# A change to a kernel

A Trainium2 kernel in Tile for eight cores. Each change is traced through the code before it is run; then its result is given, and at the end why.

## The inputs

From the reference program:

~~~python
kernel_name = 'mk_conv_preact_d4_conv_nchw16_r4_77368a'
~~~

The reference program's inputs, by name, type and shape, before any split over the cores:

~~~text
x: bfloat16 [8, 16, 128, 128]
L0_conv_w_experts: bfloat16 [3, 16, 16, 3, 3]
L0_conv_bias: bfloat16 [16]
L0_conv_fc_w: bfloat16 [3, 16]
L0_conv_fc_b: bfloat16 [3]
L1_conv_weight: bfloat16 [16, 1, 3, 3]
L3_conv_w1: bfloat16 [64, 128]
L3_conv_w2: bfloat16 [64, 64]
L3_conv_w3: bfloat16 [64, 64]
L3_conv_w4: bfloat16 [64, 64]
L3_conv_w5: bfloat16 [64, 64]
~~~

## The kernel

This version passes the check below.

~~~python
from contextlib import ExitStack
import numpy as np
import concourse.bass as bass
from concourse import mybir
from concourse.libnrt import PhysicalAddress, get_dma_mask_from_physical, logical_to_physical_core_id
from concourse.mybir import AluOpType as A, ActivationFunctionType as F
BF = mybir.dt.bfloat16
F32 = mybir.dt.float32
WP = 132
def input_shard_spec():
    return {"x": (("core_a", "core_b", "hbm"), None, None, None)}
def _bf16(a):
    return np.ascontiguousarray(a.astype(mybir.dt.np(BF)))
def _consts():
    p = np.arange(128)
    j, c = p // 16, p % 16
    same_c = (c[:, None] == c[None, :]).astype(np.float32)
    gm = ((c[:, None] // 2) == (c[None, :] // 2)).astype(np.float32) / 16.0
    dj = j[:, None] - j[None, :]
    ident = np.eye(128, dtype=np.float32)
    pz = np.arange(96)
    tz, cz, gz = pz // 48, (pz % 48) // 3, pz % 3
    ph = np.zeros((128, 96), np.float32)
    ph[cz, pz] = 1.0
    mk = np.zeros((128, 3, 8), np.float32)
    for dy in range(3):
        for jp in range(8):
            mk[:, dy, jp] = (j == jp + dy - 1)
    dc = (c[:, None] == np.arange(16)[None, :]).astype(np.float32)
    mh = np.zeros((128, 128), np.float32)
    mh[pz, np.where(tz == 1, 7, 0) * 16 + cz] = 1.0
    sel = np.zeros((128, 16), np.float32)
    row = np.arange(64)
    sel[row, (row // 32) * 8 + row % 8] = 1.0
    gs = (p[:, None] // 8 == np.arange(16)[None, :]).astype(np.float32)
    biga = np.concatenate([ident, gm, ph, same_c], 1)
    big = np.concatenate([mh, same_c * (dj >= 0), same_c * (dj <= 0), mk.reshape(128, 24), dc, sel, gs], 1)
    rd = np.zeros((16, 8, 128), np.float32)
    rb = np.zeros((16, 8, 128), np.float32)
    rh = np.zeros((16, 6, 96), np.float32)
    for d in range(8):
        rd[c, d, p] = (j == d)
        rb[c, d, p] = np.abs(j - d) <= 1
    for t in range(2):
        for g in range(3):
            rh[cz, 3 * t + g, pz] = (tz == t) & (gz == g)
    small = np.concatenate([rd.reshape(16, -1), rh.reshape(16, -1), rb.reshape(16, -1)], 1)
    h = np.arange(128)
    cnt1 = np.minimum(h + 8, 127) - np.maximum(h - 8, 0) + 1
    hh = 8 * np.arange(16)[None, :] + j[:, None]
    cnt = cnt1[hh][:, :, None] * cnt1[None, None, :] / 289.0 - 1.0
    return dict(biga=_bf16(biga), big=_bf16(big), small=_bf16(small), cnt=_bf16(cnt.reshape(128, 2048)))
def _flat(t):
    return t.rearrange("p a b -> p (a b)")
def _shift3(ap, off, n):
    f = _flat(ap)
    return bass.AP(f.tensor, f.offset + off, [list(f.ap[0]), [1, 3], [1, n]])
def kernel(tc, ins, outs):
    nc = tc.nc
    POOLQ = (3,)
    order = (
        "P00 V000 P40 V001 V400 P50 V401 M00D1 E001 M40D1 P10 V50D E401 P30 V100 V101 M50D1 M10D1 E501 P41 "
        "V30D E101 P01 M30D1 P20 V41A V01D E301 M41D1 P51 M01G1 V20D E411 P11 V51A M20D1 P42 V11D P31 E201 "
        "M51D1 P21 M11G1 V31D V42A P70 E511 M42D1 V21D E421 P52 M31G1 V700 P60 E012 M21D1 V52D P12 V701 V60D "
        "M52G1 E211 P02 V12D E311 P32 V02A M60D2 P43 V32D M12G1 E521 P22 M02D1 E602 P53 V43D P61 V53D M32G1 "
        "V22A P71 V61D E022 P13 M22G1 V71D E321 P03 E432 V13D M61D2 F20 E221 V03D P33 E612 O20 P23 V33D P62 "
        "E032 V23D F00 V62A P72 O00 E232 M62D1 V72D F10 E621 M72D1 P63 O10 E721 P73 V63D V73A E631 F30 E731 "
        "F40 O30 O40 "
    )
    cdata = _consts()
    K = {k: nc.inline_tensor(v, name="k_" + k) for k, v in cdata.items()}
    out = outs[0]
    xi = ins["x"][0]
    V, S, T, G, Q = nc.vector, nc.scalar, nc.tensor, nc.gpsimd, nc.sync
    with (
        tc.sbuf_pool(name="cst", bufs=1) as cp,
        tc.sbuf_pool(name="act", bufs=1) as ap,
        tc.sbuf_pool(name="sm", bufs=1) as sp,
        tc.sbuf_pool(name="mlp", bufs=3) as mp,
        tc.manual_schedule(),
        ExitStack() as late,
        ExitStack() as front,
    ):
        def cst(name, shape, dt=BF):
            return cp.tile(shape, dt, name="c_" + name)
        def small(name, n=1, dt=F32):
            return sp.tile([128, n], dt, name=name)
        XR = ap.tile([128, 16, 128], BF, name="XR")
        X0 = ap.tile([128, 16, WP], BF, name="X0")
        ZS = ap.tile([32, 16, WP], BF, name="ZS")
        ZX = ap.tile([96, 16, WP], BF, name="ZX")
        E0 = cst("e0", [16, 3, 16, 9])
        CA = cst("ca", [128, cdata["biga"].shape[1]])
        C16 = cst("c16", [16, cdata["small"].shape[1]])
        CB = cst("cb", [128, cdata["big"].shape[1]])
        SW = cst("sw", [16, 13])
        fcb = cst("fcb", [128, 3])
        w1n = cst("w1n", [64, 128])
        WN = [cst(f"wn{l}", [64, 2, 64]) for l in (2, 3, 4)]
        w5n = cst("w5n", [64, 2, 64])
        CNT = cst("cnt", [128, 16, 128])
        Q.dma_start(out=XR[:], in_=xi.rearrange("c (r j) w -> j c r w", j=8))
        w_e = ins["L0_conv_w_experts"]
        Q.dma_start(out=E0[:], in_=w_e[:, :, :, :, :].rearrange("n o c a b -> c n o (a b)"))
        Q.dma_start(out=C16[:], in_=K["small"][:, :])
        Q.dma_start(out=CA[:], in_=K["biga"][:, :])
        warm = small("warm", 2)
        V.memset(warm[:], 0.0)
        S.activation(warm[:, 0:1], warm[:, 1:2], F.Exp)
        xr = xi.rearrange("c (r j) w -> c r j w", j=8)
        Q.dma_start(out=CB[:], in_=K["big"][:, :])
        G.dma_start(out=SW[:, 0:3], in_=ins["L0_conv_fc_w"][:, :].rearrange("n c -> c n"))
        G.dma_start(out=SW[:, 3:4], in_=ins["L0_conv_bias"][:, None])
        G.dma_start(out=SW[:, 4:13], in_=ins["L1_conv_weight"][:, :, :, :].rearrange("c one a b -> c (one a b)"))
        G.dma_start(out=fcb[:], in_=ins["L0_conv_fc_b"][None, :].broadcast_to([128, 3]))
        G.dma_start(out=ZS[0:16, 1:16, 2:130], in_=xr[:, 0:15, 7, :])
        G.dma_start(out=ZS[16:32, 0:15, 2:130], in_=xr[:, 1:16, 0, :])
        G.dma_start(out=ZS[0:16, 0:1, 2:130], in_=xi[:, 1:2, :])
        G.dma_start(out=ZS[16:32, 15:16, 2:130], in_=xi[:, 126:127, :])
        Q.dma_start(out=w1n[:], in_=ins["L3_conv_w1"][:, :])
        for wn, l in zip(WN, (2, 3, 4)):
            Q.dma_start(out=wn[:], in_=ins[f"L3_conv_w{l}"][:, :].unsqueeze(1).broadcast_to([64, 2, 64]))
        Q.dma_start(out=w5n[:], in_=ins["L3_conv_w5"][:, :].unsqueeze(1).broadcast_to([64, 2, 64]))
        Q.dma_start(out=CNT[:], in_=K["cnt"][:, :].rearrange("p (r w) -> p r w", r=16))
        def cut(t, pos, n):
            pos[0] += n
            return t[:, pos[0] - n:pos[0]]
        pa_, pb_ = [0], [0]
        ID, gmb, phb, SC = cut(CA, pa_, 128), cut(CA, pa_, 128), cut(CA, pa_, 96), cut(CA, pa_, 128)
        MHL, VP, VN = cut(CB, pb_, 128), cut(CB, pb_, 128), cut(CB, pb_, 128)
        MK = cut(CB, pb_, 24).rearrange("p (a b) -> p a b", a=3)
        DC, SEL, GS = cut(CB, pb_, 16), cut(CB, pb_, 16), cut(CB, pb_, 16)
        VB = (VP, SC, VN)
        RD = C16[:, 0:1024].rearrange("c (d p) -> c d p", d=8)
        RH = C16[:, 1024:1600].rearrange("c (d p) -> c d p", d=6)
        RB = C16[:, 1600:2624].rearrange("c (d p) -> c d p", d=8)
        HZ = cst("hz", [128, 640])
        V.memset(HZ[:], 0.0)
        mhalf = small("mhalf", 2)
        V.memset(mhalf[:, 0:1], -0.5)
        V.memset(mhalf[:, 1:2], 0.5)
        one = small("one")
        V.memset(one[:], 1.0)
        ones = cst("ones", [128, 128], F32)
        V.memset(ones[:], 1.0)
        onec = cst("onec", [128, 1])
        V.memset(onec[:], 1.0)
        EPS = small("EPS", 2)
        V.memset(EPS[:, 0:1], 0.0)
        V.memset(EPS[:, 1:2], 1e-5)
        Y = ap.tile([128, 16, WP], BF, name="Y")
        ZY = ap.tile([96, 16, WP], BF, name="ZY")
        X1 = ap.tile([128, 16, 128], BF, name="X1")
        X2 = ap.tile([128, 18, 144], BF, name="X2")
        H = ap.tile([128, 18, 128], BF, name="H")
        XN = ap.tile([128, 16, WP], BF, name="XN")
        H3 = ap.tile([128, 18, 128], BF, name="H3")
        WH0 = cst("wh0", [96, 8, 16])
        WF = cst("wf", [128, 2, 5, 128], F32)
        WS = cst("ws", [128, 2, 5, 128])
        W5 = cst("w5", [128, 2, 32])
        V.memset(ZS[:, :, 0:2], 0.0)
        V.memset(ZS[:, :, 130:132], 0.0)
        V.memset(WH0[:], 0.0)
        V.memset(Y[:, :, 0:2], 0.0)
        V.memset(Y[:, :, 130:132], 0.0)
        V.memset(ZY[:], 0.0)
        V.memset(X2[:, :, 0:8], 0.0)
        V.memset(X2[:, :, 136:144], 0.0)
        V.memset(X2[:, 0:18:17, 8:136], 0.0)
        V.memset(H[:, 0:18:17, :], 0.0)
        V.memset(XN[:, :, 0:2], 0.0)
        V.memset(XN[:, :, 130:132], 0.0)
        V.memset(WF[:, :, 4, :], 0.0)
        V.memset(W5[:], 0.0)
        W45 = cst("w45", [128, 2, 2, 64])
        V.memset(W45[:], 0.0)
        if True:
            pr = front.enter_context(tc.psum_pool(name="pr", bufs=6))
            pa = front.enter_context(tc.psum_pool(name="pa", bufs=1))
            SMP = pa.tile([128, 512], F32, name="SMP")
            SM, PW = SMP[:, 0:128], SMP[:, 128:512]
            DUM = pa.tile([128, 512], F32, name="DUM")
            def acc_tile():
                return pr.tile([128, 512], F32, name="acc")
            def heat(n, w=384):
                for _ in range(n):
                    T.matmul(DUM[:, 0:w], HZ[:, 0:128], HZ[:, 128:128 + w], start=True, stop=True)
            def rows(q):
                return slice(4 * q, 4 * q + 4)
            def stat_pre(bn, mm, bias=None, both=None):
                V.bn_aggr(mm[:], bn[:].rearrange("p a b -> p (a b)"))
                if both is not None:
                    V.tensor_tensor(mm[:], mm[:], both, A.add)
                if bias is not None:
                    V.tensor_scalar(mm[:, 0:1], mm[:, 0:1], bias, None, A.add)
                V.scalar_tensor_tensor(mm[:, 1:2], mm[:, 0:1], mm[:, 0:1], mm[:, 1:2], A.mult, A.add)
            def variance(ve, ms):
                V.scalar_tensor_tensor(ve[:], ms[:, 0:1], ms[:, 0:1], ms[:, 1:2], A.mult, A.subtract, reverse1=True)
            def stat_post(ps, tag):
                ms, ve = small("ms" + tag, 2), small("ve" + tag)
                V.tensor_tensor(ms[:], ps, EPS[:], A.add)
                variance(ve, ms)
                return ms, ve
            def power(ve, tag, k=0):
                rs = small("rs" + tag)
                G.tensor_tensor(rs[:], ve[:], mhalf[:, k:k + 1], A.pow)
                return rs
            ME = cst("me", [128, 3, 3, 8, 16])
            MH = cst("mh", [96, 3, 2, 16])
            EV = E0[:].rearrange("c n o d -> c n d o")
            pj = [acc_tile() for b in range(4)]
            def expand(jp):
                dys = [dy for dy in range(3) if 0 <= jp + dy - 1 < 8]
                o_ap = pj[jp // 3][:, (jp % 3) * 144:(jp % 3) * 144 + 144]
                for i, dy in enumerate(dys):
                    T.matmul(o_ap, RD[:, jp + dy - 1, :], EV[:, :, dy * 3:dy * 3 + 3, :],
                             start=(i == 0), stop=(i == len(dys) - 1))
            def me_copy(b):
                n = min(3, 8 - 3 * b)
                S.copy(ME[:, :, :, 3 * b:3 * b + n, :].rearrange("p n d j o -> p (n d) j o"),
                       pj[b][:, :144 * n].rearrange("p (j m o) -> p m j o", j=n, o=16))
            def x0_copy(q):
                S.copy(X0[:, rows(q), 2:130], XR[:, rows(q), :])
            bn0 = sp.tile([128, 3, 6], F32, name="bn0")
            for q in range(3):
                V.bn_stats(bn0[:, q, :], _flat(XR[:, 4 * q:min(4 * q + 4, 11), :]))
            SA = small("SA", 2)
            junk5 = mp.tile([128, 5, 128], BF, name="junk5")
            junk = mp.tile([128, 512], BF, name="junk")
            S.activation(X0[:, 11:16, 2:130], XR[:, 11:16, :], F.Copy, accum_out=SA[:, 0:1])
            S.activation(_flat(junk5[:]), _flat(XR[:, 11:16, :]), F.Square, accum_out=SA[:, 1:2])
            GMF = cst("gmf", [128, 224], F32)
            GM, PH = GMF[:, 0:128], GMF[0:16, 128:224]
            GK, GM75 = cst("gk", [128, 128], F32), cst("gm75", [128, 128], F32)
            S.mul(GK[:], CA[:, 128:256], 1.0 / 2048.0)
            S.mul(GM75[:], CA[:, 128:256], 0.6875)
            S.copy(GMF[:], CA[:, 128:352])
            heat(22)
            for jp in range(4):
                expand(jp)
            T.matmul(SM[:, 0:2], GK[:], SA[:], start=True, stop=False)
            mm0, mt = small("mm0", 2), small("mt")
            stat_pre(bn0, mm0)
            T.matmul(SM[:, 0:2], GM75[:], mm0[:], start=False, stop=True)
            for jp in range(4, 6):
                expand(jp)
            T.matmul(pj[3][:, 96:109], SC[0:16, :], SW[:], start=True, stop=True)
            for jp in range(6, 8):
                expand(jp)
            fcs = small("fcs", 6)
            me_copy(0)
            S.mul(fcs[:, 3:6], fcb[:], 1.0 / 128.0)
            S.mul(fcs[:, 0:3], pj[3][:, 96:99], 0.125)
            wrep = small("wrep", 13)
            S.copy(wrep[:], pj[3][:, 96:109])
            me_copy(1)
            ac = [acc_tile() for q in range(5)]
            PART = [(4 * q, 4) for q in range(3)] + [(12, 2), (14, 2)]
            def part(t, q, off=0, w=128):
                r0, n = PART[q]
                return t[:, r0:r0 + n, off:off + w]
            def acc0(q):
                return ac[q][:, 0:128 * PART[q][1]]
            def id0(q):
                T.matmul(acc0(q), ID, part(XR, q), start=True, stop=False)
            id0(0)
            for t in range(2):
                for g in range(3):
                    T.matmul(pj[3][0:96, 48 * t:48 * t + 48], RH[:, 3 * t + g, :], EV[:, :, 6 * t + g, :],
                             start=(g == 0), stop=(g == 2))
            T.matmul(pj[3][:, 128:192], w1n[:], CA[0:64, 0:64], start=True, stop=True)
            me_copy(2)
            G.tensor_copy(X0[:, :, 1:2], XR[:, :, 1:2])
            G.tensor_copy(X0[:, :, 130:131], XR[:, :, 126:127])
            G.tensor_copy(ZS[:, :, 1:2], ZS[:, :, 3:4])
            G.tensor_copy(ZS[:, :, 130:131], ZS[:, :, 128:129])
            Q.dma_start(out=_flat(ZX[:])[:, 1:2111], in_=_shift3(ZS[:], 0, 2110))
            V.tensor_scalar(mt[:], SA[:, 0:1], 1.0 / 2048.0, None, A.mult)
            V.scalar_tensor_tensor(mt[:], mm0[:, 0:1], 0.6875, mt[:], A.mult, A.add)
            V.tensor_copy(X0[:, rows(0), 2:130], XR[:, rows(0), :])
            ms0, ve0 = stat_post(SM[:, 0:2], "0")
            w1T = cst("w1T", [128, 64])
            S.copy(w1T[:], pj[3][:, 128:192])
            S.copy(MH[:].rearrange("p n t o -> p t n o"), pj[3][0:96, 0:96].rearrange("p (t n o) -> p t n o", t=2, n=3))
            rs0 = power(ve0, "0")
            GR = [(0, 1), (2, 3), (4, 5), (6,), (7,)]
            box = [ap.tile([128, 4, 4 * len(g), 128], BF, name=f"box{i}") for i, g in enumerate(GR)]
            own = nc.partition_id(engines=[mybir.EngineType.Pool, mybir.EngineType.SP])
            cc = late.enter_context(tc.collective(replica_groups=[list(range(8))], shared_outs=[b[:] for b in box], sems=10))
            cc.wait_entry_barrier(synchronizes=[])
            pool_ = small("pool_")
            V.tensor_tensor(pool_[:], mt[:], ms0[:, 0:1], A.subtract)
            fp = small("fp", 3)
            V.tensor_scalar(fp[:], fcs[:, 0:3], pool_[:], None, A.mult)
            ex = small("ex", 4)
            V.tensor_copy(ex[:, 3:4], ms0[:, 0:1])
            mb = small("mb", 2, BF)
            V.tensor_copy(mb[:, 0:1], ms0[:, 0:1])
            b0 = wrep[:, 3:4]
            fr = small("fr", 3)
            V.scalar_tensor_tensor(fr[:], fp[:], rs0[:], fcs[:, 3:6], A.mult, A.add)
            V.tensor_copy(X0[:, rows(1), 2:130], XR[:, rows(1), :])
            lg = SM[:, 16:19]
            T.matmul(lg, ones[:], fr[:], start=True, stop=True)
            id0(1)
            id0(2)
            heat(2)
            id0(3)
            id0(4)
            heat(1)
            nm = small("nm")
            V.tensor_reduce(nm[:], lg, mybir.AxisListType.X, A.max, negate=True)
            smx = small("smx")
            S.activation(ex[:, 0:3], lg, F.Exp, bias=nm[:], accum_out=smx[:])
            S.copy(X0[:, 8:11, 2:130], XR[:, 8:11, :])
            V.reciprocal(smx[:], smx[:])
            V.tensor_scalar(ex[:, 0:3], ex[:, 0:3], smx[:], rs0[:], A.mult, A.mult)
            T.matmul(SM[0:96, 24:28], PH, ex[0:16, :], start=True, stop=True)
            for t in range(2):
                for g in range(3):
                    T.matmul(DUM[0:96, 480:481], RH[:, 3 * t + g, :], SW[:, 4 + 6 * t + g:5 + 6 * t + g],
                             start=(t + g == 0), stop=(t + g == 3))
            T.matmul(DUM[0:16, 384:448], GS, w1T[:], start=True, stop=True)
            w1hf = small("w1hf")
            w1b = sp.tile([16, 64], BF, name="w1b")
            S.copy(w1b[:], DUM[0:16, 384:448])
            S.copy(w1hf[0:96, :], DUM[0:96, 480:481])
            W0 = cst("w0", [128, 3, 128])
            exh = sp.tile([96, 4], F32, name="exh")
            def mix(n, dst, src, e):
                if n == 0:
                    V.tensor_scalar(dst, src, e[:, 0:1], None, A.mult)
                else:
                    V.scalar_tensor_tensor(dst, src, e[:, n:n + 1], dst, A.mult, A.add)
            def mix_dx(n, a, b):
                mix(n, _flat(W0[:, a:b, :]), ME[:, n, a:b].rearrange("p d j o -> p (d j o)"), ex)
            mix_dx(0, 0, 1)
            mix_dx(0, 1, 3)
            mix_dx(1, 0, 1)
            mix_dx(2, 0, 1)
            V.tensor_copy(exh[:], SM[0:96, 24:28])
            mix_dx(1, 1, 3)
            mix(0, WH0[:, 0:8:7, :], MH[:, 0], exh)
            mix_dx(2, 1, 3)
            mix(1, WH0[:, 0:8:7, :], MH[:, 1], exh)
            V.tensor_copy(mb[0:96, 1:2], exh[:, 3:4])
            mix(2, WH0[:, 0:8:7, :], MH[:, 2], exh)
            WHf = _flat(WH0[:])
            bn1 = sp.tile([128, 5, 6], F32, name="bn1")
            BE = small("BE")
            bias0 = BE[:, 0:1]
            def main0(q, dx):
                for i in dx:
                    T.matmul(acc0(q), W0[:, i, :], part(X0, q, 1 + i), start=False, stop=False)
            def halo0(q):
                T.matmul(acc0(q), WHf, part(ZX, q, 2), start=False, stop=True)
            def stat0(q):
                V.bn_stats(bn1[:, q, :], acc0(q))
            for q in range(5):
                main0(q, (0,))
            main0(0, (1, 2))
            halo0(0)
            for i in range(3):
                T.matmul(SM[:, 32:33], W0[:, i, :], mb[:, 0:1], start=(i == 0), stop=False)
            T.matmul(SM[:, 32:33], WHf, mb[0:96, 1:2], start=False, stop=True)
            for q in range(1, 5):
                main0(q, (1, 2))
                halo0(q)
            V.scalar_tensor_tensor(bias0, SM[:, 32:33], -1.0, b0, A.mult, A.add)
            for q in range(5):
                stat0(q)
            ORD = (0, 2, 1, 3, 4, 6, 5, 7)
            pA, pC = acc_tile(), acc_tile()
            for d in range(8):
                T.matmul(pA[:, 64 * d:64 * d + 64], RB[:, ORD[d], :], w1b[:], start=True, stop=True)
            for d in range(8):
                T.matmul(pC[:, 64 * d:64 * d + 64], RD[:, ORD[d], :], w1b[:], start=True, stop=True)
            for i in range(3):
                T.matmul(PW[:, 128 + 64 * i:192 + 64 * i], _flat(WN[i][:]), CA[0:64, 0:64], start=True, stop=True)
            T.matmul(PW[:, 320:336], _flat(w5n[:]), SEL[0:64, :], start=True, stop=True)
            for q in range(5):
                S.activation(part(X1, q).rearrange("p r w -> p (r w)"), acc0(q), F.Identity, bias=bias0)
            E1 = cst("e1", [128, 3, 8], F32)
            e1t = cst("e1t", [128, 3, 8], F32)
            w1s = wrep[:, 4:13].rearrange("p (a b) -> p a b", a=3)
            for dy in range(3):
                tgt = E1 if dy == 0 else e1t
                G.tensor_tensor(tgt[:], MK[:, dy].unsqueeze(1).broadcast_to([128, 3, 8]),
                                w1s[:, dy].unsqueeze(2).broadcast_to([128, 3, 8]), A.mult)
                if dy:
                    G.tensor_tensor(E1[:], E1[:], e1t[:], A.add)
            W1u = cst("w1u", [128, 24, 16])
            G.tensor_tensor(W1u[:], _flat(E1[:]).unsqueeze(2).broadcast_to([128, 24, 16]),
                            DC.unsqueeze(1).broadcast_to([128, 24, 16]), A.mult)
            ac = [acc_tile() for q in range(4)]
            def res1(q):
                T.matmul(ac[q][:], ID, X1[:, rows(q), :], start=True, stop=False)
            res1(0)
            res1(1)
            mm1 = small("mm1", 2)
            stat_pre(bn1, mm1, bias0)
            T.matmul(SM[:, 40:42], GM, mm1[:], start=True, stop=True)
            res1(2)
            res1(3)
            ms1, ve1 = stat_post(SM[:, 40:42], "1")
            rs1 = power(ve1, "1")
            heat(5)
            for q in (0, 1, 3):
                S.activation(Y[:, rows(q), 2:130], X1[:, rows(q), :], F.Abs, scale=-1.0, bias=ms1[:, 0:1])
            ta = mp.tile([128, 4, 128], BF, name="ta")
            V.tensor_scalar(ta[:], X1[:, rows(2), :], ms1[:, 0:1], None, A.subtract)
            W1 = cst("w1", [128, 3, 128])
            V.tensor_scalar(_flat(W1[:]), _flat(W1u[:]), rs1[:], None, A.mult)
            V.scalar_tensor_tensor(Y[:, rows(2), 2:130], ta[:], -1.0, ta[:], A.mult, A.max)
            ZYf = _flat(ZY[:])
            def top(e, r0, n):
                e.dma_start(out=ZYf[0:48, r0 * WP + 1:(r0 + n) * WP - 1], in_=_shift3(Y[112:128], (r0 - 1) * WP, n * WP - 2))
            def bot(e, r0, n):
                e.dma_start(out=ZYf[48:96, r0 * WP + 1:(r0 + n) * WP - 1], in_=_shift3(Y[0:16], (r0 + 1) * WP, n * WP - 2))
            top(Q, 1, 7)
            bot(G, 0, 7)
            top(Q, 8, 8)
            bot(G, 7, 8)
            S.copy(WF[:, :, 0:4:2, :], pA[:].rearrange("p (u k f) -> p u k f", u=2, k=2))
            def main1(q, dx=(0, 1, 2)):
                for i in dx:
                    T.matmul(ac[q][:], W1[:, i, :], Y[:, rows(q), 1 + i:129 + i], start=False, stop=False)
            def halo1(q):
                T.matmul(ac[q][:], W1H[:], ZY[:, rows(q), 2:130], start=False, stop=True)
            main1(0)
            T.matmul(SM[0:96, 48:49], PH, rs1[0:16, :], start=True, stop=True)
            rsh = sp.tile([96, 1], F32, name="rsh")
            V.tensor_copy(rsh[:], SM[0:96, 48:49])
            W1H = cst("w1hl", [96, 128])
            V.tensor_scalar(W1H[:], MHL[0:96, :], w1hf[0:96, :], rsh[:], A.mult, A.mult)
            main1(1)
            main1(2)
            halo1(0)
            main1(3, (0,))
            halo1(1)
            halo1(2)
            main1(3, (1, 2))
            halo1(3)
            S.mul(WF[:, :, 1:4:2, :], pC[:].rearrange("p (u k f) -> p u k f", u=2, k=2), -1.0)
            S.copy(WF[:, 0, 4, 0:64], pC[:, 448:512])
            S.copy(WF[:, 1, 4, 64:128], pC[:, 0:64])
            WT = []
            for i in range(3):
                pt = PW[:, 128 + 64 * i:192 + 64 * i]
                wt = cst(f"wt{i}", [128, 2, 64])
                S.copy(wt[:, 0, :], pt)
                S.mul(wt[:, 1, :], pt, -1.0)
                WT.append(wt)
            p5 = PW[:, 320:336]
            for k in range(2):
                for sg in range(2):
                    S.mul(W5[64 * k:64 * k + 64, sg, 16 * k:16 * k + 16], p5[64 * k:64 * k + 64, :], (0.025, -0.025)[sg])
            SQ = small("SQ", 10)
            V.memset(SQ[:, 8:9], 0.0)
            V.memset(SQ[:, 9:10], 2048.0 * 1e-5)
            s2, s16 = {}, {}
            for q in range(4):
                s2[q] = cst(f"s2{q}", [128, 4, 144])
            def x2(q):
                return X2[:, 1 + 4 * q:5 + 4 * q, :]
            def add2(e, q):
                e.tensor_tensor(s2[q][:, :, 0:142], x2(q)[:, :, 0:142], x2(q)[:, :, 1:143], A.add)
            def evac2(q):
                S.activation(x2(q)[:, :, 8:136], ac[q][:].rearrange("p (a b) -> p a b", a=4), F.Identity,
                             accum_out=SQ[:, 2 * q:2 * q + 1])
            def square(q):
                S.activation(junk[:], ac[q][:], F.Square, accum_out=SQ[:, 2 * q + 1:2 * q + 2])
            CL = small("CL", 4)
            for i in range(3):
                for hf in range(2):
                    T.matmul(PW[64 * hf:64 * hf + 64, 336 + i:337 + i], WT[i][0:64, 1, :], onec[0:64, :], start=True, stop=True)
            for i in range(4):
                T.matmul(PW[32 * i:32 * i + 32, 339:340], W5[:, 1, :], onec[:], start=True, stop=True, tile_position=(0, 32 * i))
            p45 = PW[:, 340:372].rearrange("p (s o) -> p s o", s=2)
            T.matmul(p45, WN[2][:].rearrange("p a b -> p (a b)"), W5[0:64, :, 0:16], start=True, stop=True)
            for q in range(4):
                evac2(q)
            S.copy(CL[:], PW[:, 336:340])
            for q in range(4):
                square(q)
            CLH = small("CLH", 2, BF)
            S.copy(CLH[:, 0:1], CL[:, 2:3])
            S.activation(CLH[:, 1:2], CLH[:, 0:1], F.Identity, scale=-1.0, bias=CL[:, 2:3])
            for k in range(2):
                for b in range(2):
                    o = 32 * k + 16 * b
                    S.copy(W45[64 * k:64 * k + 64, :, b, o:o + 16], p45[64 * k:64 * k + 64])
            ncl3 = small("ncl3")
            S.mul(ncl3[:], CL[:, 2:3], -1.0)
            av = [acc_tile() for q in range(4)]
            WH17 = (0,)
            def x17(q):
                V.tensor_tensor(H[:, 1 + 4 * q:5 + 4 * q, :], H[:, 1 + 4 * q:5 + 4 * q, :], x2(q)[:, :, 16:144], A.add)
            def xpart(q, i, lo, start=False):
                o = av[q][:].rearrange("p (r w) -> p r w", r=4)[:, lo:4, :]
                T.matmul(o, VB[i], X2[:, 4 * q + i + lo:4 * q + i + 4, 16:144], start=start, stop=False)
            def xsum(q):
                for i in (1, 2, 0):
                    xpart(q, i, 1 if q == 1 and i == 0 else 0, start=(i == 1))
            def vsum(q, part=(0, 1, 2)):
                for i in part:
                    T.matmul(av[q][:], VB[i], H[:, 4 * q + i:4 * q + i + 4, :], start=(q in WH17 and i == 0), stop=False)
                if q == 0:
                    xpart(0, 2, 3)
            def wide(q, k, st={}):
                if k == 0:
                    st[q] = mp.tile([128, 4, 144], BF, name="s4"), mp.tile([128, 4, 144], BF, name="s8")
                a4, a8 = st[q]
                if k == 0:
                    V.tensor_tensor(a4[:, :, 0:140], s2[q][:, :, 0:140], s2[q][:, :, 2:142], A.add)
                elif k == 1:
                    V.tensor_tensor(a8[:, :, 0:136], a4[:, :, 0:136], a4[:, :, 4:140], A.add)
                else:
                    V.tensor_tensor(H[:, 1 + 4 * q:5 + 4 * q, :], a8[:, :, 0:128], a8[:, :, 8:136], A.add)
            cl = [CL[:, i:i + 1] for i in range(3)]
            b5 = small("b5")
            add2(G, 2)
            add2(G, 3)
            add2(V, 0)
            wide(0, 0)
            add2(V, 1)
            wide(0, 1)
            wide(1, 0)
            wide(0, 2)
            wide(1, 1)
            x17(0)
            wide(1, 2)
            wide(2, 0)
            wide(2, 1)
            for q in (1, 2, 3):
                xsum(q)
            vsum(0)
            wide(2, 2)
            T.matmul(SM[:, 52:62], GK[:], SQ[:], start=True, stop=True)
            for i in range(4):
                for k in range(2):
                    T.matmul(SM[32 * i:32 * i + 32, 76:77], W5[:, 0, :], CLH[:, k:k + 1], start=(k == 0), stop=(k == 1), tile_position=(0, 32 * i))
            S.activation(b5[:], SM[:, 76:77], F.Identity, bias=CL[:, 3:4])
            ms2, ve2 = small("ms2", 2), small("ve2")
            DM = cst("dm", [128, 128])
            V.tensor_reduce(ms2[:], SM[:, 52:62].rearrange("p (q s) -> p s q", s=2), mybir.AxisListType.X, A.add)
            variance(ve2, ms2)
            sd2 = power(ve2, "2", 1)
            CE, RQ, c0r = small("CE", 2), small("RQ", 2), small("c0r")
            c0, rq = CE[:, 0:1], RQ[:, 0:1]
            sq, sqf = small("sq", 1, BF), small("sqf")
            G.tensor_scalar(sq[:], sd2[:], 289.0, 0.0, A.mult, A.add)
            G.tensor_copy(sqf[:], sq[:])
            V.tensor_scalar(DM[:], ID, ms2[:, 0:1], -289.0, A.mult, A.mult)
            wide(3, 0)
            DS = cst("ds", [128, 128])
            V.tensor_scalar(DS[:], ID, sd2[:], 289.0, A.mult, A.mult)
            wide(3, 1)
            wide(3, 2)
            V.reciprocal(rq, sqf[:])
            G.tensor_scalar(c0, ms2[:, 0:1], -289.0, 0.0, A.mult, A.add)
            G.tensor_tensor(c0r[:], c0, rq, A.mult)
            G.tensor_tensor(RQ[:, 1:2], rq, rq, A.mult)
            G.tensor_scalar(CE[:, 1:2], sqf[:], sqf[:], 1e-5, A.mult, A.mult)
            def edges(t, r0, n):
                return t[:, r0:r0 + n, :].rearrange("p r (g e) -> p r g e", e=8)[:, :, 0:16:15, :]
            def mpass(q):
                o = av[q][:].rearrange("p (r w) -> p r w", r=4)
                lo, n = (1, 3) if q == 0 else (0, 3) if q == 3 else (0, 4)
                T.matmul(edges(o, lo, n), DM[:], edges(CNT, 4 * q + lo, n), start=False, stop=False)
                if q in (0, 3):
                    T.matmul(o[:, q, :], DM[:], CNT[:, 5 * q, :], start=False, stop=False)
            def close(q):
                T.matmul(av[q][:], DS[:], X2[:, 1 + 4 * q:5 + 4 * q, 8:136], start=False, stop=True)
            vsum(1)
            for q in range(4):
                mpass(q)
            vsum(2, (0, 1))
            close(0)
            close(1)
            vsum(2, (2,))
            close(2)
            vsum(3)
            close(3)
            heat(9)
            bn3 = sp.tile([128, 4, 6], F32, name="bn3")
            for q in range(4):
                V.bn_stats(bn3[:, q, :], av[q][:])
                S.activation(XN[:, rows(q), 2:130], av[q][:].rearrange("p (r w) -> p r w", r=4), F.Identity, scale=rq, bias=c0r[:])
            def sums(q, e, k, st={}):
                if k == 0:
                    st[q] = mp.tile([128, 4, 128], BF, name="t3")
                    e.tensor_tensor(st[q][:], XN[:, rows(q), 1:129], XN[:, rows(q), 3:131], A.add)
                else:
                    e.tensor_tensor(H3[:, 1 + 4 * q:5 + 4 * q, :], st[q][:], XN[:, rows(q), 2:130], A.add)
            sums(0, G, 0)
            sums(0, G, 1)
            mm3 = small("mm3", 2)
            stat_pre(bn3, mm3, both=CE[:])
            T.matmul(SM[:, 72:74], GM, mm3[:], start=True, stop=True)
            sums(1, V, 0)
            ms3, ve3 = small("ms3", 2), small("ve3")
            V.tensor_tensor(ms3[:], SM[:, 72:74], RQ[:], A.mult)
            variance(ve3, ms3)
            rs3 = power(ve3, "3b")
            m3 = ms3[:, 0:1]
            M3 = small("M3", 2, BF)
            S.copy(XN[:, 8:16, 1:131:129], m3.unsqueeze(2).broadcast_to([128, 8, 2]))
            S.copy(M3[:, 0:1], m3)
            S.mul(H3[:, 0:18:17, :], m3.unsqueeze(2).broadcast_to([128, 2, 128]), 3.0)
            sums(1, V, 1)
            S.activation(H3[:, 1:9, 0:128:127], H3[:, 1:9, 0:128:127], F.Identity, bias=m3)
            V.tensor_tensor(M3[:, 1:2], m3, M3[:, 0:1], A.subtract)
            sums(2, V, 0)
            V.tensor_scalar(_flat(WS[:, 0, 0:2, :]), _flat(WF[:, 0, 0:2, :]), rs3[:], None, A.mult)
            S.activation(_flat(WS[:, 0, 2:5, :]), _flat(WF[:, 0, 2:5, :]), F.Copy, scale=rs3[:])
            S.activation(_flat(WS[:, 1, :, :]), _flat(WF[:, 1, :, :]), F.Copy, scale=rs3[:])
            sums(2, V, 1)
            sums(3, V, 0)
            sums(3, V, 1)
        OUT = ap.tile([128, 4, 512], BF, name="OUT")
        front.close()
        with tc.psum_pool(name="pm", bufs=4) as pm, tc.sbuf_pool(name="hh", bufs=1) as hp:
            sends, held = [x[1] for x in order.split() if x[0] == "O"], []
            def transfers(arm, g, sem, r0, r1):
                us = GR[g]
                q, nj, j0 = us[0] // 2, 4 * len(us), 4 * (us[0] % 2)
                rank = arm.logical % 8
                root = logical_to_physical_core_id(arm.logical - rank, arm.node_id_4, trn_type="TRN2")
                pa = PhysicalAddress.from_phys(root)
                es = [e for e in range(16) if get_dma_mask_from_physical(arm.pa.phys, root) >> e & 1]
                per = len(es) // nj
                tr = []
                for j in range(nj):
                    p0 = 16 * (j0 + j)
                    d = dict(rid=pa.rid, pnc=pa.pnc, write_sem=cc.sems[sem].sem)
                    tr.append(bass.RemoteDMATransfer(
                        dma_engine_mask=sum(1 << e for e in es[per * j:per * j + per]),
                        pieces=[([OUT[p0:p0 + 16, q, 128 * r:128 * r + 128]],
                                 [bass.Dst(box[g][16 * rank:16 * rank + 16, r, j, :], **d)]) for r in range(r0, r1)]))
                return tr, per * nj
            def send(g, r0=0, r1=4):
                held.extend((g, a, a + 2, 2 * g + a // 2) for a in range(r0, r1, 2))
                if sends.index(str(held[0][0])) >= 3 and len(held) < 4:
                    return
                inc = {h: {} for h in held}
                for arm in tc.SwitchCoreId([mybir.EngineType.Pool], n=256):
                    rank = arm.logical % 8
                    for h in held:
                        tr, k = transfers(arm, h[0], h[3], h[1], h[2])
                        if rank:
                            inc[h][rank] = k
                            cc.remote_dma_fused(tr)
                with tc.If(own == 0):
                    for h, a, b, _ in held:
                        us, n = GR[h], sends.index(str(h))
                        q, nj, j0 = us[0] // 2, 4 * len(us), 4 * (us[0] % 2)
                        for k in range(a, b):
                            h0 = 32 * q + 8 * k + j0
                            (Q if k < (4, 3, 0, 0, 0)[n] else G).dma_start(out=out[0, :, h0:h0 + nj, :].rearrange("c j w -> j c w"),
                                        in_=OUT[16 * j0:16 * j0 + 16 * nj, q, 128 * k:128 * k + 128])
                    for w in held:
                        h, a, b, sem = w
                        us = GR[h]
                        q = us[0] // 2
                        cc.wait_inc(cc.sems[sem], sum(inc[w].values()), acquire=[box[h][:, a:b]])
                        ov = out[1:8, :, 32 * q:32 * q + 32, :]
                        if len(us) == 2:
                            Q.dma_start(out=ov[:, :, 8 * a:8 * b].rearrange("a c h w -> (a c) (h w)"), in_=box[h][16:128, a:b].rearrange("p r j w -> p (r j w)"))
                        else:
                            ov = ov.rearrange("a c (r jj j) w -> (a c) r jj (j w)", jj=2, j=4)[:, a:b, us[0] % 2, :]
                            Q.dma_start(out=ov, in_=box[h][16:128, a:b].rearrange("p r j w -> p r (j w)"))
                held.clear()
            HT = [hp.tile([128, 8, 2, 512], BF, name=f"h{c}") for c in "xme"]
            HE = hp.tile([128, 16, 128], BF, name="he3")
            HM3, HE3 = [[_flat(t[:])[:, 0:2048] for t in ts] for ts in ((XR, X1, X0, Y), (X2, H, CNT, HE))]
            def unit(t, u, b, n=1):
                o = 1024 * (u % 2) + 512 * b
                return t[u // 2][:, o:o + 512 * n]
            neg = {}
            ps_, po_ = {}, {}
            cl0 = small("cl0")
            W4 = small("W4", 8)
            G.memset(W4[:, 0:2], -1.0)
            G.memset(W4[:, 2:4], -3.0)
            BI = pm.tile([128, 2, 512], F32, name="ps")
            def bias_l0():
                for i in range(2):
                    T.matmul(BI[:, 0, 2 * i:2 * i + 2], WS[:, 0, 3 - i, :], M3[:], start=True, stop=True)
                V.scalar_tensor_tensor(W4[:, 4:8], BI[:, 0, 0:4], 1.0, W4[:, 0:4], A.mult, A.mult, accum_out=cl0[:])
            def span(t, u, n=1):
                return t[:, u:u + n].rearrange("p u k f -> p (u k f)")
            last_ = {}
            def after_split(first):
                slots.append(None)
                old = slots[-5] if len(slots) > 4 else None
                for v in old or ():
                    tc.add_manual_dep(first.ins, v.ins.name, mybir.DependencyInfo(mybir.DependencyClass.Sync, mybir.DependencyReason.DATA), reason="slot reuse")
            slots, slot_of = [None], {}
            def step_p(u8, l):
                q, u = u8 // 2, u8 % 2
                ps = ps_[u8] = pm.tile([128, 2, 512], F32, name="ps")
                mms = []
                if l == 0:
                    for k in range(2):
                        mm = [(WS[:, u, 2 * k + 1, :], XN[:, 4 * q:4 * q + 4, 2:130]), (WS[:, u, 2 * k, :], H3[:, 1 + 4 * q:5 + 4 * q, :])]
                        if u == k:
                            mm.append((WS[:, u, 4, :], H3[:, 4 * q + 2 * u:4 * q + 2 * u + 4, :]))
                        if k and len(slots) == 1:
                            bias_l0()
                        for i, (w, r) in enumerate(mm):
                            mms.append(T.matmul(ps[:, k, :], w, r, start=(i == 0), stop=(i == len(mm) - 1)))
                else:
                    w = WT[l - 1]
                    for i, (sg, t) in enumerate(zip((0, 1, 0), HT)):
                        for b in range(2):
                            for a in range(2):
                                sl = slice(64 * a, 64 * a + 64)
                                mms.append(T.matmul(ps[64 * (b ^ a):64 * (b ^ a) + 64, a, :], w[sl, sg, :], t[sl, u8, b ^ a, :],
                                                    start=(i == 0), stop=(i == 2)))
                after_split(mms[0])
                last_[u8] = mms[-1]
                slot_of[u8] = len(slots) - 1
            def step_v(u8, l, how):
                if how in "01":
                    dst, src = HT[0][:, u8, int(how), :], ps_[u8][:, int(how), :]
                else:
                    dst, src = span(HT[0], u8), _flat(ps_[u8][:])
                b = cl[l - 1] if l else cl0[:]
                if l == 3:
                    for k in range(2):
                        if how not in "01" or int(how) == k:
                            neg[u8, k] = how in "A1"
                    dst = unit(HM3, u8, int(how)) if how in "01" else unit(HM3, u8, 0, 2)
                    if how in "A1":
                        v = S.activation(dst, src, F.Relu, scale=-1.0, bias=ncl3[:])
                    else:
                        v = V.tensor_scalar(dst, src, b, 0.0, A.add, A.min)
                elif how in "A1":
                    v = S.activation(dst, src, F.Identity, bias=b)
                else:
                    v = V.tensor_scalar(dst, src, b, None, A.add)
                if how in "01":
                    if how == "0" and l == 0:
                        tc.declare_no_dep(v.ins, last_[u8].ins, reason="other bank")
                    mates = slots[slot_of[u8]] or []
                    for m in mates:
                        tc.declare_no_dep(v.ins, m.ins, reason="other bank")
                    slots[slot_of[u8]] = mates + [v]
            def step_f(g):
                po_[g] = pm.tile([128, 2, 512], F32, name="ps")[:, 0, :]
                mms = []
                for i, (w, sg, t) in enumerate(((W45, 0, HT[0]), (W45, 1, HT[1]), (W45, 0, HT[2]), (W5, 1, HM3), (W5, 0, HE3))):
                    for s_i in range(2):
                        for u in GR[g]:
                            if w is W45:
                                o = 64 * (u % 2)
                                mms.append(T.matmul(po_[g][o:o + 64], W45[:, sg, s_i, :], t[:, u, s_i, :],
                                                    start=(i == 0 and s_i == 0), stop=False, tile_position=(0, o)))
                                continue
                            o = 64 * (u % 2) + 32 * s_i
                            sn = 0 if t is HM3 and neg[u, s_i] else sg
                            mms.append(T.matmul(po_[g][o:o + 32], w[:, sn, :], unit(t, u, s_i),
                                                start=False, stop=(i == 4), tile_position=(0, o)))
                after_split(mms[0])
            def step_o(g):
                q, u = GR[g][0] // 2, GR[g][0] % 2
                p = slice(64 * u, 64 * u + 64 * len(GR[g]))
                for a, b in ((0, 2), (2, 4)) if str(g) == sends[4] else ((0, 4),):
                    c = slice(128 * a, 128 * b)
                    V.scalar_tensor_tensor(OUT[p, q, c].rearrange("p (r w) -> p r w", w=128), po_[g][p, c].rearrange("p (r w) -> p r w", w=128), b5[p, :],
                                           XN[p, 4 * q + a:4 * q + b, 2:130], A.add, A.add)
                    send(g, a, b)
            for step in order.split():
                k, a = step[0], int(step[1])
                if k == "P":
                    step_p(a, int(step[2]))
                elif k == "V":
                    step_v(a, int(step[2]), step[3])
                elif k == "M":
                    n = int(step[4])
                    (G if step[3] == "G" else V).tensor_scalar(span(HT[1], a, n), span(HT[0], a, n), 0.0, None, A.min)
                elif k == "E":
                    n = int(step[3])
                    if step[2] != "3":
                        S.activation(span(HT[2], a, n), span(HT[1], a, n), F.Exp)
                        continue
                    hv = [(u, b) for u in range(a, a + n) for b in range(2)]
                    while hv:
                        m = 1
                        while m < len(hv) and neg[hv[m]] == neg[hv[0]]:
                            m += 1
                        S.activation(unit(HE3, *hv[0], m), unit(HM3, *hv[0], m), F.Exp, scale=-1.0 if neg[hv[0]] else 1.0)
                        hv = hv[m:]
                elif k == "F":
                    step_f(a)
                elif k == "O":
                    step_o(a)
~~~

## The check

Each version is built for the chip and then run in the instruction-level simulator with its race detector on. The run must end, and the outputs must be finite and agree with the reference within bounds. A version can fail by a data race, a semaphore race, a deadlock, NaN or inf, wrong values, a read of memory that it has not written, or a refusal by the build. The simulator fills memory that was never written with NaN and refuses most reads of bytes that still belong to an earlier tile. Tile gives a tile its slot at its first write; tiles of one tag take their slots in the order in which the code first writes them, while other ready work may be reordered; a deadlock over slots is found when the kernel is built. The race detector takes semaphore waits and drains, with what follows from them, as order. Queue order serves between TensorE's matmuls and transposes, except in the row-tile case below; on another engine it does not order a compute instruction's write after an earlier compute instruction's read, whatever the distance. It also counts as data races, when nothing orders them, two engines on one PSUM bank and 32-partition quadrant, reads included; two matmuls from different row tiles of one tiling mode into one bank and quadrant; and two Pool instructions in which different Q7 cores both read or both write the same 16 partitions, the cores being counted from each operand's start partition. A wait on an engine's compute instruction covers its earlier compute instructions. Most reads of SBUF or PSUM bytes last written under another tensor's name are refused, padding included.

## Change 1, to the kernel above

~~~diff
--- before.py
+++ after.py
@@ -59,13 +59,13 @@
     nc = tc.nc
     POOLQ = (3,)
     order = (
-        "P00 V000 P40 V001 V400 P50 V401 M00D1 E001 M40D1 P10 V50D E401 P30 V100 V101 M50D1 M10D1 E501 P41 "
-        "V30D E101 P01 M30D1 P20 V41A V01D E301 M41D1 P51 M01G1 V20D E411 P11 V51A M20D1 P42 V11D P31 E201 "
-        "M51D1 P21 M11G1 V31D V42A P70 E511 M42D1 V21D E421 P52 M31G1 V700 P60 E012 M21D1 V52D P12 V701 V60D "
-        "M52G1 E211 P02 V12D E311 P32 V02A M60D2 P43 V32D M12G1 E521 P22 M02D1 E602 P53 V43D P61 V53D M32G1 "
-        "V22A P71 V61D E022 P13 M22G1 V71D E321 P03 E432 V13D M61D2 F20 E221 V03D P33 E612 O20 P23 V33D P62 "
-        "E032 V23D F00 V62A P72 O00 E232 M62D1 V72D F10 E621 M72D1 P63 O10 E721 P73 V63D V73A E631 F30 E731 "
-        "F40 O30 O40 "
+        "P00 P10 V00A V100 P20 V101 M00D1 E001 M10D1 P01 V20D E101 P40 V01A M20D1 P50 E201 M01D1 V40D E011 "
+        "P21 V500 V501 P11 V21A M40D2 P30 V11D E402 M21G1 P60 M11D1 V30D E111 P41 V600 V601 P02 M30D1 E211 "
+        "M60G1 V41D P12 E301 P51 V02D V12A P31 M41D1 V51A P70 M02D2 V31D E021 M51G1 P03 V70D E121 P22 E411 "
+        "M31D1 P42 V03D E311 M70G1 P13 V42D E511 P32 V22A V13D M42G1 E602 P52 V32D P71 V52D E032 P61 M22D2 "
+        "M52G1 F00 V61D E222 V71D P23 E421 M61G1 O00 P33 M71D1 E521 V23D P43 E711 P53 V33D E231 F10 V43D E331 "
+        "E611 V53D P62 E431 O10 P72 E531 V62D F20 V72A M62D1 E621 M72D1 P63 O20 E721 P73 V63D F30 V73D E631 "
+        "E731 F40 O30 O40 "
     )
     cdata = _consts()
     K = {k: nc.inline_tensor(v, name="k_" + k) for k, v in cdata.items()}
~~~

### Trace

1. The diff has one hunk, the `order` string. No tile, pool, semaphore or shape line changes. It alters the following.
   - a) The interleaving of P, V, M and E steps, and so the rotation of the four `ps` slots (two PSUM banks each) and the order of the accesses to `HT[0..2]`.
   - b) Which V steps come in halves, with their `declare_no_dep` and `slots` lists.
   - c) The positions of the E..3 steps (writes to `HE3`) and of the F steps (reads of it).
   - d) The order of the O steps, and so `sends`.

2. (a) Does each P find its inputs from the layer below? `step_p(u,l)` for l>0 reads `t[sl, u8, b ^ a, :]` of all three HT tiles, so V, M and E of layer l-1 must come earlier in the string.
   - First trips: P01 follows V00A, M00D1, E001. P21 follows V20D, M20D1, E201. P11 follows V100, V101, M10D1, E101.
   - Middle: P51 follows V500/V501, M40D2 (units 4 and 5) and E402. P03 follows V02D, M02D2, E021. P13 follows E121. P71 and P61 follow M60G1, M70G1, E602. P23 and P33 follow M22D2, E222.
   - Last: P63 follows V62D, M62D1, E621. P73 follows V72A, M72D1, E721.
   
   All P steps are fed.

3. Can the four `ps` slots lock up? The tiles open after some of the P and F steps are these.
   - P00 and BI, with BI consumed inside the first P by `bias_l0`; then {00,10}, {10,20}, {20,01}, {01,40}, {40,50}, {50,21}.
   - P51 gives {02,12,51}. P42 gives {03,22,42}. P32 gives {22,13,32}.
   - F00 gives {71,61,F0}. F10 gives {43,53,F1}. F30 gives {73,F3}. F40 gives {F3,F4}.
   
   At most three are open, and every reader of an older tile stands earlier in the string than the P that needs its place. For strict rotation, the tile four places back is also closed at each point: at P33 the four before it are 71, 61, F0 and 23, and 71 was closed by V71D. No cycle of slots appears.

4. (b) Halves are now V100/V101, V500/V501 and V600/V601, all at layer 0. For how "0", `tc.declare_no_dep(v.ins, last_[u8].ins, reason="other bank")` drops the edge to the last matmul. That matmul writes `ps[:, 1, :]`, because the k loop ends at 1, while V100 reads `ps_[u8][:, 0, :]`. The banks differ.
   - The second half goes to ScalarE on bank 1 and keeps its edge to the last matmul.
   - `slot_of[1]` is 2. P50 is the sixth append, so its `slots[-5]` is `slots[2]`, and both halves of unit 1 are made dependencies.
   - V00A is whole, so `slots[1]` stays None and the ordinary release covers it.
   
   No conflict is found here.

5. (d) `sends` becomes 0,1,2,3,4. O30 appends two entries and returns, since index 3 >= 3 and 2 < 4. O40 runs in two parts because `str(g) == sends[4]`: the first makes three entries and returns, the second makes four and sends. Semaphore indices `2 * g + a // 2` run 0 to 9 with `sems=10`. The tuple `(4, 3, 0, 0, 0)[n]` is indexed 0 to 4 and only picks between the Q and G queues. This closes.

6. (c) `step_f(g)` reads, for every u in `GR[g]`, `HT[0..2]` of layer 2, then `(W5, 1, HM3), (W5, 0, HE3)` through `unit(t, u, s_i)`. So E of layer 3 for each unit of the group must precede F.
   - F00, units 0 and 1: E032 has n=2 and stands before it. Fed.
   - F20, units 4 and 5: E431 and E531 stand before it. Fed.
   - F40, unit 7: E731 stands directly before it. Fed.

7. F10, units 2 and 3: the string reads "V33D E231 F10 V43D E331". E231 parses as a=2, layer 3, n=1, so only unit 2 is written. Unit 3 is written by E331, after F10. `unit(HE3, 3, b)` is `t[1]`, the tile H, at flat columns 1024 + 512b, which are rows 8 to 15. Were those bytes ever written? Yes, under H's own name, by `wide`: `V.tensor_tensor(H[:, 1 + 4 * q:5 + 4 * q, :], ...)` in the front stage. F10 therefore takes finite window sums in place of exp(min(z,0)). Since E331 comes later in trace order, dependency tracking makes it wait for F10 (write after read) and cannot reverse the pair. The rows of unit 3's output would be wrong by W5 times those sums, visible only at the final comparison.

8. F30, unit 6: the string reads "P73 V63D F30 V73D E631 E731 F40". E631, the only step that writes unit 6 of `HE3`, stands after F30. `unit(HE3, 6, 0)` is `t[3]`, built from `HE = hp.tile([128, 16, 128], BF, name="he3")`, at flat columns 0 to 511; s_i=1 gives 512 to 1023.

9. Does anything else write he3 before F30? The tuple is `(X2, H, CNT, HE)`: units 0 and 1 fall in X2, 2 and 3 in H, 4 and 5 in CNT, and only 6 and 7 in HE. E032, E231, E331, E431 and E531 write the first three. No memset names HE. The writers of HE are E631 and E731, both after F30. `neg[6, s_i]` is set by V63D, so Python raises no KeyError and the matmul `T.matmul(po_[g][o:o + 32], w[:, sn, :], unit(t, u, s_i), ...)` is emitted with HE as its moving operand.

10. Can scheduling rescue it? The kernel runs under `tc.manual_schedule()`, and dependencies follow the traced accesses. F30's read of HE has no earlier writer to wait for, and E631 becomes a write after that read. The tile has not even had a first write, which is what gives it a slot. Its bytes are either unassigned, NaN-filled, or still another tile's. In every case the read is of memory he3 never wrote.

11. Do the remaining M and E steps close? M22D2 follows V22A and V32D. E222 follows M22D2. M61G1 precedes E611, and M71D1 precedes E711. These are sound, so the faults are F10 and F30.

12. Ranking: F30's read of unwritten he3 is certain on every schedule, and is met when the read is built or executed. F10's stale read of H is equally certain but stays finite until outputs are compared. If the unwritten bytes were let through they would appear as NaN, but the read itself is the earlier event. The forecast is a failure by a read of never-written memory.

Verdict before the run: it reads memory that it has not written, or goes out of bounds (chance of passing: 3 in 100).

### Result

The version read memory that it had not written, or went out of bounds.

~~~text
concourse.bass_interp.WorkerFailure: Worker process crashed during simulation: 1 (exit code 1), 2 (exit code 1), 3 (exit code 1), 4 (exit code 1), 5 (exit code 1), 6 (exit code 1), 7 (exit code 1), 8 (exit code 1)
Worker 1 raised RuntimeError: Attempt to read data for sbuf tensor he3_704 (id: 131) accessed memory that's uninitialized
(The other workers' errors are in this exception's `raised`, and on stderr.)
~~~

## Trying a fix

Steps 8 to 10 found it: `he3_704` (id 131) is the tile `HE`, named "he3", read by F30 ahead of E631. Worker 1 raised the printed error; all eight crashed. Step 7's F10 ahead of E331 is the same slip and is mended too.

~~~diff
--- before.py
+++ after.py
@@ -64,6 +64,6 @@
         "M60G1 V41D P12 E301 P51 V02D V12A P31 M41D1 V51A P70 M02D2 V31D E021 M51G1 P03 V70D E121 P22 E411 "
         "M31D1 P42 V03D E311 M70G1 P13 V42D E511 P32 V22A V13D M42G1 E602 P52 V32D P71 V52D E032 P61 M22D2 "
-        "M52G1 F00 V61D E222 V71D P23 E421 M61G1 O00 P33 M71D1 E521 V23D P43 E711 P53 V33D E231 F10 V43D E331 "
-        "E611 V53D P62 E431 O10 P72 E531 V62D F20 V72A M62D1 E621 M72D1 P63 O20 E721 P73 V63D F30 V73D E631 "
+        "M52G1 F00 V61D E222 V71D P23 E421 M61G1 O00 P33 M71D1 E521 V23D P43 E711 P53 V33D E231 V43D E331 F10 "
+        "E611 V53D P62 E431 O10 P72 E531 V62D F20 V72A M62D1 E621 M72D1 P63 O20 E721 P73 V63D V73D E631 F30 "
         "E731 F40 O30 O40 "
     )
~~~

Each F now follows E of layer 3 for all its units: F10 follows E231 and E331, F30 follows E631. The order among P and F steps is unchanged, so the four `ps` slots rotate as before; the places F10 and F30 take were closed by V23D and V72A. No tile or semaphore is added. The remaining risk is a race or wrong value in the new interleaving that the early crash hid, though every P step is fed. Chance of passing: 88 in 100.

The patched version passed the check.

The pass confirms that F30 behind E631 removes the refused read; the patched version was not run on a chip. The patch cures both slips and keeps change 1's interleaving otherwise. It gives up issuing F10 before V43D and E331, and F30 before V73D and E631. F10's move was not tested alone, so the runs do not prove it was needed; the code does.

## Why change 1 failed

The deciding rule is the check's: a version can fail by a read of memory that it has not written. It comes from the check as printed; the missing write comes from the code. Before change 1, "E631 F30" and "E232" ahead of F10 protected these reads.

A chip would be harmed: by the code, F30 would multiply leftover bytes into the output (not run).

The trace in hindsight. Steps 8 to 10 decided it: they name the tile, its two writers and F30 ahead of both.

Step 7 errs on the size: "wrong by W5 times those sums". The matmul would use the window sums in place of the exponentials, so the error is W5 times the difference between the two.

The second fault, F10 before E331 reading stale `H` rows 8 to 15, was not shown by the run, which stopped at `he3`. It follows from the code, and the patched version does not have it. The pass also settles, for the simulator, the half-step and send doubts of steps 4 and 5. The slots of step 3 are settled by change 1's own run, which got past the build, where a deadlock over slots would be found; the patched version built and ran to its end as well.

To carry over. When a hand-written step order is rearranged, list for every consuming step each unit in its group and find that unit's producing step earlier in the string, decoding the unit-count digit (E231 covers one unit, E232 two). Also note which tile backs each unit: here a reused tile would hide the slip as stale values, while a fresh one is refused as uninitialized.
